# A change to a kernel

A Trainium2 kernel in raw Bass. Each change is traced through the code before it is run; then its result is given, and at the end why.

## The inputs

From the reference program:

~~~python
kernel_name = 'mk_recurrent_d1_jaxref_r8_95ae8a'
_drawn_inputs = setup_inputs
def setup_inputs(seed: int=0):
    np.random.seed(seed)
    _w = jnp.asarray
    def _L0_attn_setup():
        import jax, jax.numpy as jnp
        import numpy as np
        D_MODEL, N_HEADS, LATENT, ROPE = (512, 128, 64, 64)
        HEAD_DIM = D_MODEL // N_HEADS
        B, S = (2, 128)
        key = jax.random.key(seed)
        ks = jax.random.split(key, 9)
        def w(k, i, o):
            return jax.random.normal(k, (i, o), dtype=jnp.float32) * (1.0 / np.sqrt(i))
        return {'x': jax.random.normal(ks[0], (B, S, D_MODEL), dtype=jnp.float32), 'Wq_down': w(ks[1], D_MODEL, LATENT), 'Wq_up': w(ks[2], LATENT, N_HEADS * HEAD_DIM), 'Wq_rope': w(ks[3], D_MODEL, N_HEADS * ROPE), 'Wkv_down': w(ks[4], D_MODEL, LATENT), 'Wk_up': w(ks[5], LATENT, N_HEADS * HEAD_DIM), 'Wv_up': w(ks[6], LATENT, N_HEADS * HEAD_DIM), 'Wk_rope': w(ks[7], D_MODEL, ROPE), 'Wo': w(ks[8], N_HEADS * HEAD_DIM, D_MODEL)}
    _L0_attn_in = _L0_attn_setup()
    def _L0_ffn_setup():
        import jax, jax.numpy as jnp
        import numpy as np
        LORA_SCALING = 1.0 / 2.0
        def _qlora_linear(x, wq, A, B):
            w = jnp.tile(wq, (1, 4))
            base = x @ w.T
            lora = x @ A.T @ B.T
            return base + lora * LORA_SCALING
        key = jax.random.key(seed)
        ks = jax.random.split(key, 10)
        d, h, r = (512, 1376, 2)
        return {'x': jax.random.normal(ks[0], (16, 1, d), dtype=jnp.float32), 'w1q': jax.random.normal(ks[1], (h, d // 4), dtype=jnp.float32) * 0.02, 'a1': jax.random.normal(ks[2], (r, d), dtype=jnp.float32) * 0.02, 'b1': jax.random.normal(ks[3], (h, r), dtype=jnp.float32) * 0.02, 'w3q': jax.random.normal(ks[4], (h, d // 4), dtype=jnp.float32) * 0.02, 'a3': jax.random.normal(ks[5], (r, d), dtype=jnp.float32) * 0.02, 'b3': jax.random.normal(ks[6], (h, r), dtype=jnp.float32) * 0.02, 'w2q': jax.random.normal(ks[7], (d, h // 4), dtype=jnp.float32) * 0.02, 'a2': jax.random.normal(ks[8], (r, h), dtype=jnp.float32) * 0.02, 'b2': jax.random.normal(ks[9], (d, r), dtype=jnp.float32) * 0.02}
    _L0_ffn_in = _L0_ffn_setup()
    _d = {'L0_attn_x': _L0_attn_in['x'], 'L0_attn_Wq_down': _L0_attn_in['Wq_down'], 'L0_attn_Wq_up': _L0_attn_in['Wq_up'], 'L0_attn_Wq_rope': _L0_attn_in['Wq_rope'], 'L0_attn_Wkv_down': _L0_attn_in['Wkv_down'], 'L0_attn_Wk_up': _L0_attn_in['Wk_up'], 'L0_attn_Wv_up': _L0_attn_in['Wv_up'], 'L0_attn_Wk_rope': _L0_attn_in['Wk_rope'], 'L0_attn_Wo': _L0_attn_in['Wo'], 'L0_ffn_w1q': _L0_ffn_in['w1q'], 'L0_ffn_a1': _L0_ffn_in['a1'], 'L0_ffn_b1': _L0_ffn_in['b1'], 'L0_ffn_w3q': _L0_ffn_in['w3q'], 'L0_ffn_a3': _L0_ffn_in['a3'], 'L0_ffn_b3': _L0_ffn_in['b3'], 'L0_ffn_w2q': _L0_ffn_in['w2q'], 'L0_ffn_a2': _L0_ffn_in['a2'], 'L0_ffn_b2': _L0_ffn_in['b2']}
    _x0 = _d['L0_attn_x']
    _d['L0_attn_x'] = jax.random.normal(jax.random.fold_in(jax.random.key(seed), 1), (8, 256, 512), dtype=_x0.dtype)
    del _x0
    return _d
def setup_inputs(seed=0):
    import zlib
    import numpy as np
    out = dict(_drawn_inputs(seed))
    spreads = {}
    factors = {}
    for name, (base, spread) in spreads.items():
        noise = np.random.default_rng([zlib.crc32(name.encode()), seed]).standard_normal(out[name].shape)
        drawn = base * np.exp(spread * noise) if base else spread * noise
        out[name] = jnp.asarray(drawn.astype(out[name].dtype))
    for name, factor in factors.items():
        out[name] = (out[name] * factor).astype(out[name].dtype)
    return out
~~~

## The kernel

This version passes the check below. Parts that the changes do not touch are left out, as marked.

~~~python
import concourse.bass as bass
from concourse import mybir
from contextlib import ExitStack
F32 = mybir.dt.float32
F32R = mybir.dt.float32r
F16 = mybir.dt.float16
BF16 = mybir.dt.bfloat16
ALU = mybir.AluOpType
ACT = mybir.ActivationFunctionType
AX = mybir.AxisListType
B, S, D = 8, 256, 512
T = B * S
H, HD, LAT, ROPE = 128, 4, 64, 64
KD = D // 128
GH, SH = 16, 4
G, NS = H // GH, GH // SH
PH = 2
G2 = H // (PH * NS)
NBP = B // 2
NT = G2 * NBP
# ... lines 21 to 25 left out
CH = 512
NC = T // CH
# ... lines 28 to 32 left out
SPLIT_FROM = 2 * NS
# ... lines 34 to 36 left out
def region(nc, offset, *tensors):
    ctx = ExitStack()
    with ctx:
        if offset:
            ctx.enter_context(nc.sbuf_tensor(f"below_{tensors[0][0]}", [128, offset // 4], F32))
        return [ctx.enter_context(nc.sbuf_tensor(name, shape, dt)) for name, shape, dt in tensors]
# ... lines 43 to 51 left out
class AttentionSemaphores:
    def __init__(self, sem, ct_lo, w_ready):
        self.ct_lo, self.w_ready = ct_lo, w_ready
        self.proj_done = sem("proj_done")
        self.ct_in = [sem(f"ct_in{s}") for s in range(NS)]
# ... lines 57 to 63 stand in the diff
    eng.wait_ge(semaphore, value)
    eng.sem_inc(passed, 1)
# ... lines 66 to 85 left out
def attn_ffn_layer(nc, x, wq_down, wq_up, wq_rope, wkv_down, wk_up, wv_up, wk_rope, wo,
                   w1qT, a1T, b1T, w3qT, a3T, b3T, w2qT, a2T, b2T, out):
    v_dram = nc.dram_tensor("v_scratch", [T, H * HD], F32, kind="Internal").ap()
    c_dram = nc.dram_tensor("c_scratch", [2, H * HD, T], F32, kind="Internal").ap()
    s_dram = nc.dram_tensor("s_scratch", [128, T], F32, kind="Internal").ap()
# ... lines 91 to 95 left out
    with top:
        def sb(ctx, name, shape, dt=F32):
            return ctx.enter_context(nc.sbuf_tensor(name, shape, dt))
        def sem(name):
            return top.enter_context(nc.semaphore(name))
        passed = sem("passed")
# ... lines 102 to 109 left out
        at_sems = AttentionSemaphores(sem, ct_lo, w_ready)
# ... lines 111 to 118 left out
        with room:
# ... lines 120 to 131 left out
            first = project_inputs(nc, sb, sem, passed, x_tok, wq_down, wkv_down, wk_rope, a1T, a3T, wv_up, wq_up, wk_up, v_dram, c_dram, s_dram,
# ... lines 133 to 170 left out
def project_inputs(nc, sb, sem, passed, x_tok, wq_down, wkv_down, wk_rope, a1T, a3T, wv_up, wq_up, wk_up, v_dram, c_dram, s_dram,
# ... lines 172 to 177 left out
    with ctx:
# ... lines 179 to 227 left out
        def wait_tile(eng, u):
            done = sum(by_vector(v) == by_vector(u) for v in range(u + 1))
# ... lines 230 to 372 left out
        def vector(dve):
            steps = [0]
# ... lines 375 to 398 left out
            def normalise(c):
                for i in range(NTL):
                    n = c * NTL + i
                    wait(dve, transposed, (c - 2) * NTL + i + 1)
                    if i == 0:
                        wait(dve, xs_step, 3 * (c - 1))
                    nc.vector.tensor_scalar(xn[c % 2][:, i, :], x_in[:, n, :], mv[:, n, 0:1], rs[:, 3, n:n + 1],
                                            ALU.subtract, ALU.mult).then_inc(pre.xn_ready, 1)
# ... lines 407 to 526 left out
def attention(nc, sb, sem, at_sems, passed, xh, xl, kc, krlh, c_in, probs, w_stage, wh, wl, wq_rope, w_staged, w_hi,
              w_ready, ident, unit, pf, pw, v_dram, c_dram, o_dram, stored, c_loaded, ct_hi, ct_lo, pre, store_tile, empty_tile, raise_up):
    KC = 64 + 3 * HD * PH
    STEPS = NBP * NS
    ctx = ExitStack()
    with ctx:
# ... lines 533 to 541 left out
        o_sb = sb(ctx, "o_sb", [128, 2, S])
# ... lines 543 to 549 left out
        pj = ctx.enter_context(nc.psum_tensor("pj", [128, 2 * S], F32))
# ... lines 551 to 556 stand in the diff
        FILLS = 3 * (NS + 1)
        proj_done = at_sems.proj_done
        qh_done = sem("qh_done")
        ql_done = at_sems.ql_done
        s2_in = [sem(f"s2_in{s}") for s in range(NS)]
        ct_in = at_sems.ct_in
# ... lines 563 to 567 left out
        mrow_in = at_sems.mrow_in
# ... lines 569 to 575 stand in the diff
        av_done = at_sems.av_done
        o_evac = at_sems.o_evac
        o_stored = at_sems.o_stored
        class At:
            def __init__(self, g, first, last):
                self.g, self.first, self.last = g, first, last
            def live(self, k):
                return (k >= 0 or not self.first) and (k < STEPS or not self.last)
            def step(self, k):
                return self.g * STEPS + k
            def turn(self, k):
                return self.g * NBP + k // NS
            def split(self, k):
# ... lines 589 to 594 stand in the diff
                body(at, k)
                head(eng, k)
            with eng.Fori(1, G2 - 1) as g:
                at = At(g, False, False)
                for k in range(STEPS):
# ... lines 600 to 604 left out
        def load_content(sp, at, k, heads=PH):
            s, u, bp = k % NS, at.step(k), (k // NS) % NBP
# ... lines 607 to 627 left out
        def sync(sp, head, tail):
# ... lines 629 to 633 left out
            def load_v(at, k):
                bp = (k // NS) % NBP
                if at.live(k - 2 * NS):
                    hold(sp, passed, vx_ready, at.step(k) - NS)
                if at.first:
                    tiles_stored(sp, stored, range(NE * bp + 8, NE * bp + 12))
                sp.dma_start(v_it[:, bp % 2, :, :],
                             v_dram[bp * CH:(bp + 1) * CH, bass.ds(at.g * (PH * NS * HD), PH * NS * HD)]
                             .rearrange("(n p) d -> p n d", p=128)).then_inc(v_loaded, 16)
            def next_content(at, k):
                bp = (k // NS + 1) % NBP
# ... lines 645 to 658 stand in the diff
            def body(at, k):
                if at.live(k) and k < STEPS:
                    if k % NS == 0:
                        if k or not at.first:
                            content_split(sp, at, k)
                        load_v(at, k)
                        if at.live(k + NS):
                            next_content(at, k)
                    if k > 1 or not at.first:
                        load_content(sp, at, k)
                if at.live(k - 1) and k <= STEPS:
                    copy_queries(at, k - 1)
                if at.first:
# ... lines 672 to 681 stand in the diff
                    if k in (14, 15):
                        stage_w(at.g + 1, k - 12, NS * at.g + k - 9)
            groups(sp, body, head, tail)
        def gpsimd(pool, head, tail):
# ... lines 686 to 688 left out
            def body(at, k):
                s, u = k % NS, at.step(k)
                if at.live(k) and k < STEPS:
                    if at.first and k < 2:
                        pads(k + 2)
                        pool.wait_ge(slot_zeroed, k + 3)
# ... lines 695 to 705 stand in the diff
                        hold(pool, passed, exp_done, 2 * u - 7)
                        hold(pool, passed, av_done, u - 7)
                        nc.gpsimd.tensor_copy(pw[:, s, 0, 0], pf[:, 2]).then_inc(hi_done[0][1], 1)
                    for kt in range(1 if odd else 2):
                        hold(pool, passed, hi_done[kt][odd], n)
                        nc.gpsimd.tensor_tensor(pw[:, s, kt, 1], pf[:, 2 * odd + kt], pw[:, s, kt, 0],
                                                ALU.subtract).then_inc(lo_done[kt][odd], 1)
# ... lines 713 to 716 left out
            def whole(at, k):
# ... lines 718 to 728 left out
                nc.gpsimd.tensor_copy(va1[:, s, :, :, lo:lo + HD], v[1]).then_inc(vx_ready, 1)
            def planes(at, k):
                first = 5 * (at.turn(k) - SPLIT_FROM // NS)
                hold(pool, passed, v_loaded, 16 * (at.turn(k) + 1))
                left = v_it[:, (k // NS) % 2].rearrange("p n d -> p (n d)")
                for n in range(3):
                    nc.gpsimd.tensor_copy(vt[:, n, :], left).then_inc(v_step, 1)
                    hold(pool, passed, v_step, first + 2 * n + 1)
# ... lines 737 to 742 stand in the diff
                for b in range(2):
                    for n in range(3):
                        ins = nc.gpsimd.tensor_copy(kept[:, b, n, :, :, :, HD * b:HD * b + HD], planes_of[:, b, n])
                        if n == 2:
                            ins.then_inc(vx_ready, 2)
            def refill(g, s):
                hold(pool, passed, w_hi, g * NS + s + 1)
# ... lines 750 to 767 left out
        def scalar(act, head, tail):
# ... lines 769 to 771 left out
            def body(at, k):
# ... lines 773 to 778 left out
                if at.live(k - 1) and k <= STEPS:
                    act.wait_ge(proj_done, at.step(k))
                    if at.first and k <= NS:
                        act.wait_ge(slot_zeroed, k)
                    for e in range(PH):
                        nc.scalar.activation(slot1[0:64, (k - 1) % NS, e, :, :],
                                             bank(k - 1)[64 * e:64 * e + 64, :].rearrange("p (a n) -> p a n", a=2),
                                             ACT.Copy).then_inc(qh_done, 1)
# ... lines 787 to 791 left out
                if at.first and k == NS:
                    nc.scalar.activation(unit[:, :], ident[:, :], ACT.Copy).then_inc(unit_ready, 1)
                if at.last and s == 0:
                    tail(act, k, True)
# ... lines 796 to 802 stand in the diff
                    if ending:
                        max_row(at, k - 3, sx[0:16, 0, 0:128])
                    p = (k - 3) // 2
                    act.wait_ge(mrow_ready, at.g * (STEPS // 2) + p + 1)
                    act.dma_start(slot1[KC:KC + 1, 2 * (p % 2):2 * (p % 2) + 2, :, :, :].bitcast(F32),
# ... lines 808 to 826 stand in the diff
                nc.scalar.activation(mrow[:, p % 2, :], row, ACT.Copy, bias=-SHIFT).then_inc(mrow_ready, 1)
            def exponentials(at, k, kt):
                v = at.step(k)
                if at.split(k):
                    dst = pf[:, 2 * (k % 2) + kt]
                    if at.first and k == SPLIT_FROM:
                        tiles_stored(act, stored, range(NC * NE))
                    if not at.first or k >= SPLIT_FROM + 2:
                        act.wait_ge(lo_done[kt][k % 2], at.pairs(k) - 1)
                else:
                    dst = probs[:, k % NS, kt]
                    if kt == 0 and at.live(k - NS):
                        act.wait_ge(av_done, v - 3)
                act.wait_ge(st_done, 2 * v + kt + 1)
                nc.scalar.activation(dst, st[:, kt], ACT.Exp, scale=SCALE).then_inc(exp_done, 1)
            def rounded(at, k):
                v = at.step(k)
                act.wait_ge(av_done, v - 3)
                odd = k % 2
                for kt in (1,) if odd else (0, 1):
                    act.wait_ge(exp_done, 2 * v + kt + 1)
                    nc.scalar.activation(pw[:, k % NS, kt, 0], pf[:, 2 * odd + kt], ACT.Copy).then_inc(hi_done[kt][odd], 1)
            def refill(g, s):
                act.wait_ge(w_staged[s % 2], 32 * g + 16 * (s // 2) + 16)
                nc.scalar.activation(wh[:, s], w_stage[:, s % 2], ACT.Copy).then_inc(w_hi, 1)
            groups(act, body, head, tail)
        def vector(dve, head, tail):
            def content_lo(parity, t):
                c = content[parity % 2]
                dve.wait_ge(ct_hi, t + 1)
                nc.vector.tensor_tensor(c[:, 0:4:3, :], twice(c_in), c[:, 1:3, :], ALU.subtract).then_inc(ct_lo, 1)
            def remainder(at, k):
                dve.wait_ge(hi_done[1][1], at.pairs(k))
                nc.vector.tensor_tensor(pw[:, k % NS, 1, 1], pf[:, 3], pw[:, k % NS, 1, 0],
                                        ALU.subtract).then_inc(lo_done[1][1], 1)
            def maxima(at, k, half):
                p, i = (k // 2) % 2, k % 2
                dve.wait_ge(smax_done, 2 * at.step(k) + half + 1)
                lo = 8 * i + 4 * half
                nc.vector.tensor_reduce(mx[:, p, lo:lo + 4], sx[:, :, :].rearrange("p a (b k) -> p (a b) k", b=2),
# ... lines 867 to 874 stand in the diff
                        dve.wait_ge(qh_done, 2 * at.step(k) + e - 1)
# ... lines 876 to 878 left out
                    if k % NS == 0:
                        if at.first:
                            head(dve, k, True)
# ... lines 882 to 908 stand in the diff
                            for e in range(PH):
                                j = 32 * (PH * h + e)
                                if part is None:
                                    v_part, p = (va0, va1)[kt][:, s, h, e, :], probs[:, s, kt, h, e * S:(e + 1) * S]
                                else:
                                    v_part, p = vb[:, s, 2 * h + kt, e, :], pw[:, s, kt, part, h, e * S:(e + 1) * S]
                                m = NV if part is None and kt else NL
                                last = nc.tensor.matmul(ob[j:j + m, s // 2, :], v_part, p,
                                                        start=(s % 2 == 0 and kt == 0 and not part),
                                                        stop=(s % 2 == 1 and kt == 1 and part != 0), tile_position=(0, j))
# ... lines 919 to 926 stand in the diff
                    if at.first and k == 2:
                        pe.wait_ge(unit_ready, 1)
                    last = nc.tensor.matmul(row, mx[:, (k // 2) % 2, :], unit[:, :], start=True, stop=True)
                last.then_inc(mt_done, 1)
            def scores(at, k, kt):
                s, v = k % NS, at.step(k)
                b = 2 * ((k // NS) % NBP)
                if kt == 0:
                    pe.wait_ge(s2_in[s], 16 * (at.turn(k) + 1))
                if kt == 0 and k % 2 == 0:
# ... lines 937 to 939 left out
                    pe.wait_ge(mrow_in[s // 2], 16 * (at.turn(k) + 1))
                if at.live(k - 1):
                    pe.wait_ge(exp_done, 2 * v - 1 + kt)
# ... lines 943 to 948 left out
            def row_scores(at, k, half):
# ... lines 950 to 952 left out
                if not half:
                    pe.wait_ge(qh_done, 2 * v + 2)
                    pe.wait_ge(ct_in[s], 64 * (at.turn(k) + 1))
# ... lines 956 to 961 left out
            def project(at, k):
# ... lines 963 to 966 left out
                if at.first and k == 1:
                    pe.wait_ge(pre.krl_done, NC)
                    pe.wait_ge(pre.lora_raw_done, NC)
# ... lines 970 to 978 stand in the diff
                                                start=(c == 0 and n == 0), stop=(c == KD - 1 and n == 2))
                last.then_inc(proj_done, 1)
            def body(at, k):
                if at.first:
                    for n in LATE.get(k, ()):
                        raise_up(pe, NC - 1, n)
                if at.last and k >= STEPS:
                    drain(at, k)
                    return
# ... lines 988 to 1023 stand in the diff
           w2qT, a2T, b2T, out_tok):
    NR = len(FR)
    NI = CH // 128
    MT = 11
    LR = 4 * RANK + 4
    PIECE = (32, 32, FR[2] - 64)
    x_raw, = region(nc, 32768, ("x_raw", [128, KD, T], F32))
    x_raw_h, = region(nc, 0, ("x_raw_h", [128, KD, T], F32))
# ... lines 1032 to 1036 left out
    den, num = region(nc, AT_W + 4096, ("den", [128, KD, CH], F32), ("num", [128, KD, CH], F32))
    s_raw, sh = region(nc, AT_P, ("s_raw", [128, T], F32), ("sh", [128, T], F32R))
    sl, = region(nc, AT_P, ("sl", [128, T], F32R))
    hh, hl, zh = region(nc, AT_KC, ("hh", [128, NR, CH], F32R), ("hl", [128, NR, CH], F32R), ("zh", [128, CH], F32R))
    hid, hsum, gate, gt, res = region(nc, AT_SLOTS, ("hid", [128, NR, 4, CH], F32), ("hsum", [128, 2, CH], F32),
                                      ("gate", [128, 2, CH], F32), ("gt", [128, 2, CH], F32), ("res", [128, 2, CH], F32))
    spare_tile, = region(nc, AT_CIN - 2048, ("spare_tile", [128, CH], F32))
# ... lines 1044 to 1093 left out
    r_stored = sem("r_stored")
# ... lines 1095 to 1101 stand in the diff
    ol_done = sem("ol_done")
# ... lines 1103 to 1120 left out
    def ending(c):
# ... lines 1122 to 1129 left out
    def spread_den(sp, c):
        for kt in range(KD):
            sp.dma_start(den[:, kt, :], r_dram[c % 2, 32 * kt:32 * kt + 32, :].unsqueeze(1).broadcast_to([32, HD, CH])
                         ).then_inc(den_spread, 16)
    def load_num(sp, c):
        for kt in range(KD):
# ... lines 1136 to 1153 stand in the diff
                     .rearrange("g e q r n -> (g e q) r n")).then_inc(loaded, 16)
# ... lines 1155 to 1161 stand in the diff
            sp.dma_start(s_raw[:, cs], s_dram[:, cs]).then_inc(s_loaded[c], 16)
# ... lines 1163 to 1175 left out
        if k in (5, 9):
            w = (k - 5) // 4
            src = (w1qT, w3qT)[w]
            raw = x_raw[:, :, w * CH:(w + 1) * CH]
# ... lines 1180 to 1182 left out
                         src[:, 3 * FB + 256:3 * FB + 320].rearrange("p (j f) -> p j f", j=2)).then_inc(w13_loaded[w], 16)
# ... lines 1184 to 1190 stand in the diff
            store_recip(sp, 0)
        if k == 13:
            sp.wait_ge(at_sems.proj_done, projected(11))
# ... lines 1194 to 1207 left out
                sp.dma_start(b2_raw[row:row + 3 * RANK], blocks(b2T).unsqueeze(0).broadcast_to([3, RANK, 4, 128])).then_inc(b2_loaded, 16)
# ... lines 1209 to 1230 stand in the diff
    def sync_rest(sp):
        def chunk(c):
            def load_xt(i):
                sp.dma_start(xt[:, i % 2, :], x_tok[:, c * NI + i, :]).then_inc(xt_loaded[i % 2], 16)
            wait(sp, res_done, c * NI)
# ... lines 1236 to 1249 stand in the diff
                    for half in range(2):
# ... lines 1251 to 1254 left out
                sp.wait_ge(res_done, c * NI + i + 1)
# ... lines 1256 to 1270 stand in the diff
            sp.wait_ge(out_stored[i], 16 * (NC * NI // 2 + i))
    def pool_tail(pool, k):
        if k == 0:
            pool.wait_ge(at_sems.w_ready, NS * G2)
            nc.gpsimd.memset(b13_raw[:, :], 0.0).then_inc(b_zero, 1)
        if k in (4, 8):
            w = k // 4 - 1
            pool.wait_ge(at_sems.proj_done, projected(4 * w + 3))
            nc.gpsimd.memset(x_raw[:, :, w * CH + FB:w * CH + 384], 0.0).then_inc(pad_zero, 1)
        if k == 6:
            pool.wait_ge(at_sems.av_done, NS * (NT - NBP))
# ... lines 1282 to 1287 left out
    def pool_rest(pool):
        def summed(c, n):
# ... lines 1290 to 1292 left out
            if n >= KD:
                pool.wait_ge(num_done, c * 2 * KD + n - KD + 1)
            pool.wait_ge(loaded, 16 * (earlier + 1))
            nc.gpsimd.tensor_tensor(num[:, n % KD, :], num[:, n % KD, :], tile, ALU.add).then_inc(num_done, 1)
        def normalise(c, kt):
            if kt == 0:
                pool.wait_ge(den_spread, (c + 1) * 16 * KD)
            pool.wait_ge(num_done, (2 * c + 1) * KD + kt + 1)
            nc.gpsimd.tensor_tensor(num[:, kt, :], num[:, kt, :], den[:, kt, :], ALU.mult).then_inc(on_done, 1)
# ... lines 1302 to 1317 stand in the diff
            normalise(0, kt)
        for c in range(NC):
            chunk(c)
    def weight_o_hi(act, n):
        act.wait_ge(wo_loaded, 16)
        nc.scalar.activation(woh[:, 2 * n:2 * n + 2, :], wo_raw[:, 2 * n:2 * n + 2, :], ACT.Copy).then_inc(wo_hi, 1)
    def act_tail(act, k, waiting=False):
        if waiting:
            if k == 16:
                weight_o_hi(act, 1)
                act.wait_ge(w2_loaded, 16 * NR)
                for r in range(NR):
                    nc.scalar.activation(blocks(w2h[0:FR[r], r, :]), w2_raw[r][0:FR[r]], ACT.Copy).then_inc(w2_hi, 1)
                act.wait_ge(b2_loaded, 16 * 4)
                for landed in at_sems.ct_in:
                    act.wait_ge(landed, 64 * NT)
                nc.scalar.activation(hh[:, 0, :], b2_raw, ACT.Copy, scale=0.5).then_inc(b2_hi, 1)
# ... lines 1335 to 1354 left out
    def act_rest(act):
        def hi_part(c, r):
# ... lines 1357 to 1362 left out
            nc.scalar.activation(hh[0:n, r, :], hsum[0:n, 1, :], ACT.Copy).then_inc(hh_done, 1)
        def output_hi(c, kt):
            act.wait_ge(on_done, c * KD + kt + 1)
            nc.scalar.activation(oh[:, c % 2, kt, :], num[:, kt, :], ACT.Copy).then_inc(oh_done, 1)
        def chunk(c):
            for m in range(MT):
# ... lines 1369 to 1373 left out
                    wait(act, hid_done, c * MT)
# ... lines 1375 to 1382 stand in the diff
                act.wait_ge(y_done, c * NI + i + 1)
# ... lines 1384 to 1404 left out
    def vector_tail(dve, k, waiting=False):
# ... lines 1406 to 1437 left out
        if k == 18:
            dve.wait_ge(den_loaded, 32)
            nc.vector.reciprocal(den1[1][:, :], den1[1][:, :]).then_inc(recip, 1)
# ... lines 1441 to 1447 stand in the diff
        def lo_part(c, r):
# ... lines 1449 to 1452 left out
            nc.vector.tensor_tensor(hl[0:n, r, :], hsum[0:n, 1, :], hh[0:n, r, :],
                                    ALU.subtract).then_inc(hl_done, 1)
        def add_block(c, r, j):
            n = FR[r]
            step = (c * NR + r) * 3 + j
            dve.wait_ge(hid_done, c * MT + min(4 * r + j, MT - 1) + 1)
            if j > 1:
                dve.wait_ge(hs_step, step - 1)
# ... lines 1461 to 1478 left out
        def chunk(c):
            for m in range(MT):
# ... lines 1481 to 1486 left out
                product = nc.vector.tensor_tensor(hid[0:n, r, j, :], up[m % 4][0:n, :], gate[0:n, m % 2, :], ALU.mult)
                if r == 2:
                    lo = 32 * j
                    product = nc.vector.tensor_tensor(hid[lo:lo + PIECE[j], r, 3, :], up[m % 4][96:96 + PIECE[j], :],
                                                      gate[96:96 + PIECE[j], m % 2, :], ALU.mult)
                product.then_inc(hid_done, 1)
                if j == 1 and r == 1:
# ... lines 1494 to 1501 stand in the diff
                add_block(c, 2, j)
# ... lines 1503 to 1505 left out
            nc.vector.tensor_copy(zh[:, :], zp[:, :]).then_inc(zh_done, 1)
# ... lines 1507 to 1513 stand in the diff
                if ending(c) and i == NI - 1:
# ... lines 1515 to 1529 left out
    def wide(pe, c, m, both=(0, 1)):
        cs = slice(c * CH, (c + 1) * CH)
        r, j = m // 4, m % 4
        for w in both:
            dst, done = ((gp, gate_done), (up, up_done))[w]
# ... lines 1535 to 1548 left out
    def tensor_rest(pe):
        def chunk(c):
            cs = slice(c * CH, (c + 1) * CH)
            banks = (gp, gate_done), (up, up_done)
            def narrow(m):
                r, j = m // 4, m % 4
                for w, (dst, done) in enumerate(banks):
# ... lines 1556 to 1559 left out
                    if j < 2:
                        last.then_inc(done, 1)
            def bank_free(m):
                if m >= 4:
                    pe.wait_ge(hid_done, c * MT + m - 3)
                elif m < 2:
                    wait(pe, hid_done, c * MT)
# ... lines 1567 to 1573 stand in the diff
                    pe.wait_ge(a2_done, 2)
# ... lines 1575 to 1671 left out
        elif name in ("Wq_up", "Wk_up"):
# ... lines 1673 to 1685 left out
~~~

## The check

Each version is built for the chip and then run in the instruction-level simulator with its race detector on. The run must end, and the outputs must be finite and agree with the reference within bounds. A version can fail by a data race, a semaphore race, a deadlock, NaN or inf, wrong values, a read of memory that it has not written, or a refusal by the build. The simulator fills memory that was never written with NaN and refuses most reads of bytes that still belong to an earlier tile.

## Change 1, to the kernel above

~~~diff
--- before.py
+++ after.py
@@ -57,7 +57,8 @@
         self.st_done = sem("st_done")
         self.av_done = sem("av_done")
         self.o_evac = sem("o_evac")
-        self.o_stored = sem("o_stored")
+        self.o_stored = [sem(f"o_stored{q}") for q in range(2)]
+        self.lo_done = [[sem(f"lo_done{kt}{odd}") for odd in range(2)] for kt in range(2)]
         self.ql_done = sem("ql_done")
         self.mrow_in = [sem(f"mrow_in{i}") for i in range(2)]
 def hold(eng, passed, semaphore, value):
@@ -551,6 +552,8 @@
         ob = ctx.enter_context(nc.psum_tensor("ob", [128, 2, S], F32))
         def bank(k):
             return ob[:, :, :].rearrange("p a n -> p (a n)") if k % 2 else pj[:, :]
+        def row_place(k):
+            return ob[0:16, 1 - (k - 1) // 2 % 2, 0:128]
         slot_zeroed = sem("slot_zeroed")
         k1_filled = sem("k1_filled")
         vx_filled = sem("vx_filled")
@@ -569,7 +572,7 @@
         st_done = at_sems.st_done
         exp_done = sem("exp_done")
         hi_done = [[sem(f"hi_done{kt}{odd}") for odd in range(2)] for kt in range(2)]
-        lo_done = [[sem(f"lo_done{kt}{odd}") for odd in range(2)] for kt in range(2)]
+        lo_done = at_sems.lo_done
         v_step = sem("v_step")
         v_loaded = sem("v_loaded")
         vx_ready = sem("vx_ready")
@@ -589,6 +592,8 @@
                 return k < 0 if self.last else k >= SPLIT_FROM or not self.first
             def pairs(self, k):
                 return self.g * (STEPS // 2) + (k - SPLIT_FROM) // 2 + 1
+            def pair(self, k):
+                return self.g * (STEPS // 2) + k // 2
         def groups(eng, body, head, tail):
             at = At(0, True, False)
             for k in range(STEPS):
@@ -645,14 +650,14 @@
                 if at.first and bp:
                     tiles_stored(sp, stored, range(NE * bp, NE * bp + 8))
                 load_c(sp, c_dram, c_in, at.g if bp else at.g + 1, bp, c_loaded)
-            def store_o(at, k, pieces=(0, 1, 2, 3)):
-                bp = (k // NS) % NBP
+            def store_o(at, k):
+                bp, q = (k // NS) % NBP, (k // 2) % 2
                 g = at.g if k >= 0 else at.g - 1
-                hold(sp, passed, o_evac, at.turn(k) + 1)
-                for h, q in ((n // 2, n % 2) for n in pieces):
+                hold(sp, passed, o_evac, at.pair(k) + 1)
+                for h in range(2):
                     b = 2 * bp + h
                     sp.dma_start(o_dram[bass.ds(g, 1), :, q, :, b * S:(b + 1) * S].rearrange("a e p n -> (a e) p n"),
-                                 o_sb[64 * h:64 * h + 64, q, :]).then_inc(o_stored, 16)
+                                 o_sb[64 * h:64 * h + 64, q, :]).then_inc(o_stored[q], 16)
             def stage_w(g, s, ready):
                 hold(sp, passed, w_ready, ready)
                 load_w(sp, w_stage, wq_rope, g, s, w_staged)
@@ -672,10 +677,10 @@
                     for n in LATE.get(k, ()):
                         store_tile(sp, NC - 1, n)
                 if at.last and k > STEPS:
-                    if k in (STEPS + 1, STEPS + 6):
-                        store_o(at, k - 6 if k == STEPS + 1 else k - 7)
-                elif k % NS and at.live(k - k % NS - 5):
-                    store_o(at, k - k % NS - 5, ((), (0,), (1, 2), (3,))[k % NS])
+                    if k < STEPS + 5:
+                        store_o(at, 2 * k - 26)
+                elif k % 2 and at.live(k - 9):
+                    store_o(at, k - 9)
                 if not at.last:
                     if k in (1, 2):
                         stage_w(at.g + 1, k - 1, NS * at.g + k + 2)
@@ -695,11 +700,12 @@
                         pool.wait_ge(k1_filled, k + 3)
                 if at.live(k - 4) and k - 4 < STEPS:
                     kk = k - 4
-                    if at.split(kk):
-                        if s == 1:
-                            planes(at, kk - 1)
-                    else:
+                    if not at.split(kk):
                         whole(at, kk)
+                if s == 2 and at.live(k - 6) and at.split(k - 6):
+                    planes(at, k - 6)
+                if s == 3 and at.live(k - 7) and at.split(k - 7):
+                    kept_planes(at, k - 7)
                 if at.live(k - 4) and at.split(k - 4):
                     odd, n = k % 2, at.pairs(k - 4)
                     if odd:
@@ -737,6 +743,7 @@
                     if n < 2:
                         nc.gpsimd.tensor_tensor(left, left, vt[:, n, :], ALU.subtract).then_inc(v_step, 1)
                         hold(pool, passed, v_step, first + 2 * n + 2)
+            def kept_planes(at, k):
                 hold(pool, passed, av_done, at.step(k))
                 planes_of = vt[:, :, :].rearrange("p l (n e a b r) -> p b l a n e r", e=PH, a=2, b=2, r=HD)
                 kept = vb[:, :, :, :, 2:NL].rearrange("p (a b) n e (l c) -> p b l a n e c", b=2, l=3)
@@ -796,7 +803,7 @@
                 ending = at.last and k > STEPS
                 rows = k % 2 and at.live(k - 3) and (not ending or k == STEPS + 1)
                 if rows and not ending:
-                    max_row(at, k - 3, ob[0:16, 1, 0:128])
+                    max_row(at, k - 3, row_place(k))
                 if at.live(k - 4) and k - 4 < STEPS:
                     exponentials(at, k - 4, 0)
                 if rows:
@@ -808,19 +815,25 @@
                                   mrow[:, p % 2, :].bitcast(F32)).then_inc(mrow_in[p % 2], 16)
                 if at.live(k - 4) and k - 4 < STEPS:
                     exponentials(at, k - 4, 1)
-                    if at.split(k - 4):
-                        rounded(at, k - 4)
+                if ending:
+                    if k < STEPS + 5:
+                        evacuate(at, 2 * k - 24)
+                elif k % 2 == 0 and at.live(k - 8):
+                    evacuate(at, k - 8)
+                if at.live(k - 4) and k - 4 < STEPS and at.split(k - 4):
+                    rounded(at, k - 4)
                 if s == (2 if at.first and k < NS else 1) and k < STEPS and at.live(k + NS):
                     content_hi(k // NS + 1, at.turn(k) + 1)
-                if s == 0 and at.live(k - 5):
-                    act.wait_ge(av_done, at.step(k) - 4)
-                    if at.live(k - 5 - NS):
-                        act.wait_ge(o_stored, 64 * at.turn(k - 5))
-                    nc.scalar.activation(o_sb[:, :, :], ob[:, :, :], ACT.Copy).then_inc(o_evac, 1)
                 if k in (13, 14, 15) and not at.last:
                     refill(at.g + 1, k - 13)
                 if k == 0 and not at.first:
                     refill(at.g, 3)
+            def evacuate(at, k):
+                q = (k // 2) % 2
+                act.wait_ge(av_done, at.step(k) + 2)
+                if at.live(k - NS):
+                    act.wait_ge(o_stored[q], 32 * at.turn(k))
+                nc.scalar.activation(o_sb[:, q, :], ob[:, q, :], ACT.Copy).then_inc(o_evac, 1)
             def max_row(at, k, row):
                 p = k // 2
                 act.wait_ge(mt_done, at.g * (STEPS // 2) + p + 1)
@@ -867,8 +880,8 @@
                                         axis=AX.X, op=ALU.max).then_inc(red_done, 1)
             def body(at, k):
                 split = k % 2 == 0 and at.live(k - 5) and at.split(k - 5)
-                if split and k % NS == 0:
-                    remainder(at, k - 5)
+                if k % NS == (3 if at.first and k < NS else 2) and k < STEPS and at.live(k - k % NS + NS):
+                    content_lo(k // NS + 1, at.turn(k) + 1)
                 if at.live(k - 1) and k <= STEPS:
                     s = (k - 1) % NS
                     for e in range(PH):
@@ -882,27 +895,30 @@
                         if at.last:
                             tail(dve, k, True)
                     maxima(at, k - 1, 0)
-                    if split and k % NS == 2:
+                    if split:
                         remainder(at, k - 5)
-                    if k % NS == 3 and k < STEPS and at.live(k + 1):
-                        content_lo(k // NS + 1, at.turn(k) + 1)
                     maxima(at, k - 1, 1)
             groups(dve, body, head, tail)
         def tensor(pe, head, tail):
-            def values(at, k, steps=1):
-                s, v = k % NS, at.step(k)
-                if steps:
-                    pe.wait_ge(exp_done, 2 * (v + steps))
-                    pe.wait_ge(vx_ready, v + steps)
-                    if at.split(k):
-                        for done in lo_done[0] + lo_done[1]:
-                            pe.wait_ge(done, at.pairs(k + steps - 1))
+            def product(at, k):
+                v = at.step(k)
+                pe.wait_ge(exp_done, 2 * (v + 2))
+                if at.split(k):
+                    pe.wait_ge(vx_ready, NS * (at.turn(k) + 1))
+                    for done in lo_done[0] + lo_done[1]:
+                        pe.wait_ge(done, at.pairs(k))
+                else:
+                    pe.wait_ge(vx_ready, v + 2)
                 if at.first and k == 0:
                     pe.wait_ge(vx_filled, FILLS)
-                if at.last and k == 3 * NS:
-                    pe.wait_ge(o_evac, at.turn(k))
-                elif s == 0:
+                if at.last and k > 2 * NS:
+                    pe.wait_ge(o_evac, at.pair(k))
+                else:
                     pe.wait_ge(ql_done, 2 * v + 4 * NS)
+                for i in range(2):
+                    values(at, k + i)
+            def values(at, k):
+                s = k % NS
                 for kt in range(2):
                     for part in range(2) if at.split(k) else (None,):
                         for h in range(2):
@@ -919,8 +935,8 @@
                 last.then_inc(av_done, 1)
             def transpose_maxima(at, k, row):
                 pe.wait_ge(red_done, 2 * at.step(k) + 4)
-                if k % NS and k < 3 * NS and (k > NS or not at.first):
-                    pe.wait_ge(o_evac, at.turn(k))
+                if not (at.last and k + 3 > STEPS) and at.live(k - 6):
+                    pe.wait_ge(o_evac, at.pair(k - 6) + 1)
                 if at.first and k == 0:
                     last = nc.tensor.transpose(row, mx[:, 0, :].bitcast(F32), ident[:, :])
                 else:
@@ -970,9 +986,7 @@
                 if k % 2 and at.live(k - 3):
                     pe.wait_ge(mrow_ready, at.g * (STEPS // 2) + (k - 1) // 2)
                 for c in range(KD):
-                    if c == 2 and k % NS == 0 and at.live(k - 2 * NS) and at.split(k - 2 * NS):
-                        turn(at, k - 2 * NS)
-                    if c == KD - 1 and at.live(k - 1):
+                    if c == (KD - 1 if k % 2 or not at.live(k - 2 * NS) else KD - 2) and at.live(k - 1):
                         row_scores(at, k - 1, 1)
                     for n, (w, xx) in enumerate(((wh, xh), (wh, xl), (wl, xh))):
                         last = nc.tensor.matmul(bank(k), w[:, s, c, :], xx[:, c, ts],
@@ -988,36 +1002,32 @@
                 if at.live(k - 4):
                     scores(at, k - 4, 0)
                 if k % 2 and at.live(k - 3):
-                    transpose_maxima(at, k - 3, ob[0:16, 1, 0:128])
+                    transpose_maxima(at, k - 3, row_place(k))
                 if at.live(k - 4):
                     scores(at, k - 4, 1)
                 if at.live(k - 1):
                     row_scores(at, k - 1, 0)
-                if k % NS == 0 and at.live(k - 2 * NS) and not at.split(k - 2 * NS):
-                    turn(at, k - 2 * NS)
+                if k % 2 == 0 and at.live(k - 2 * NS):
+                    product(at, k - 2 * NS)
                 project(at, k)
-            def turn(at, k):
-                for i in range(NS):
-                    values(at, k + i, 0 if i else NS)
             def drain(at, k):
                 if k == STEPS:
                     for kt in range(2):
                         scores(at, 12, kt)
                     row_scores(at, 15, 0)
-                    turn(at, 8)
+                    product(at, 8)
                     row_scores(at, 15, 1)
                     for kt in range(2):
                         scores(at, 13, kt)
                     transpose_maxima(at, 14, sx[0:16, 0, 0:128])
-                    values(at, 12)
+                    product(at, 10)
                 if k == STEPS + 1:
-                    values(at, 13)
+                    product(at, 12)
                 if k in (STEPS + 2, STEPS + 3):
                     for kt in range(2):
                         scores(at, k - 4, kt)
                 if k == STEPS + 3:
-                    values(at, 14)
-                    values(at, 15)
+                    product(at, 14)
             groups(pe, body, head, tail)
         return sync, gpsimd, scalar, vector, tensor, kx, first_content
 def finish(nc, sb, at_sems, passed, sem, x_tok, xh, xl, lora, lora_raw, mk, ident, stored, s_dram, o_dram, r_dram, wo, w1qT, b1T, w3qT, b3T,
@@ -1095,7 +1105,7 @@
     den_spread = sem("den_spread")
     num_loaded = sem("num_loaded")
     num_done = sem("num_done")
-    part_loaded = [sem(f"part_loaded{i}") for i in range(KD + 3)]
+    part_loaded = [sem(f"part_loaded{i}") for i in range(5)]
     xt_loaded = [sem(f"xt_loaded{i}") for i in range(2)]
     on_done = sem("on_done")
     oh_done = sem("oh_done")
@@ -1136,18 +1146,20 @@
             sp.dma_start(num[:, kt, :],
                          o_dram[4 * kt:4 * kt + 4, :, :, 2:NV, c * CH:(c + 1) * CH]
                          .rearrange("g e q r n -> (g e q) r n")).then_inc(num_loaded, 16)
-    x_tile, xl_tile = x_raw_h[:, 3, 3 * CH:], x_raw[:, 3, 3 * CH:]
+    x_tile = x_raw_h[:, 3, 3 * CH:]
     def num_part(c, n):
+        if n < KD:
+            return den[:, n, :], part_loaded[0], KD * c + KD - 1
         if c == 0:
-            if n < KD:
-                return den[:, n, :], part_loaded[n], 0
-            return ((x_tile, part_loaded[KD], 0), (xl_tile, part_loaded[KD + 1], 0))[n % 2][:2] + ((n - KD) // 2,)
-        if n % 2:
-            return spare_tile[:, :], part_loaded[KD + 2], (c - 1) * KD + n // 2
-        return x_tile, part_loaded[KD], 2 + (c - 1) * KD + n // 2
+            tile = (0, 1, 2, 0)[n - KD]
+            return (x_tile, hh[:, 1, :].bitcast(F32), hh[:, 2, :].bitcast(F32))[tile], part_loaded[1 + tile], int(n == 2 * KD - 1)
+        i = n % 2
+        return (x_tile, spare_tile[:, :])[i], part_loaded[1 + 3 * i], (0 if i else 2) + 2 * (c - 1) + (n - KD) // 2
     def load_num_part(sp, c, n):
         tile, loaded, _ = num_part(c, n)
-        if n >= (KD + 2 if c == 0 else 2):
+        if c == 0 and n == 2 * KD - 1:
+            sp.wait_ge(num_done, KD + 1)
+        if c and n >= KD + 2:
             sp.wait_ge(num_done, c * 2 * KD + n - 1)
         kt, row = n % KD, NV + 2 * HD * (n // KD)
         sp.dma_start(tile, o_dram[4 * kt:4 * kt + 4, :, :, row:row + 2 * HD, c * CH:(c + 1) * CH]
@@ -1155,7 +1167,8 @@
     def sync_tail(sp, k):
         if k == 5:
             tiles_stored(sp, stored, range(NC * NE))
-            sp.wait_ge(at_sems.av_done, NS * (NT - NBP))
+            for done in at_sems.lo_done[0] + at_sems.lo_done[1]:
+                sp.wait_ge(done, (NS * (NT - NBP) - SPLIT_FROM) // 2)
         if k in (5, 6, 8, 9):
             c = (5, 6, 8, 9).index(k)
             cs = slice(c * CH, (c + 1) * CH)
@@ -1184,7 +1197,8 @@
             sp.dma_start(raw[:, 2, 352:352 + PIECE[2]], src[:, 3 * FB + 320:4 * FB]).then_inc(w13_loaded[w], 16)
         if k == 11:
             sp.wait_ge(at_sems.ct_lo, NT)
-            sp.wait_ge(at_sems.o_stored, 64 * (NT - 3))
+            for q in range(2):
+                sp.wait_ge(at_sems.o_stored[q], 32 * (NT - 3))
             load_den(sp, 0)
         if k == 14:
             sp.wait_ge(recip, 1)
@@ -1209,22 +1223,24 @@
         if k == 16:
             sp.wait_ge(at_sems.proj_done, projected(15))
             load_num(sp, 0)
-            for n in range(KD + 2):
+            for n in range(KD + 1):
                 load_num_part(sp, 0, n)
             for landed in at_sems.ct_in:
                 sp.wait_ge(landed, 64 * NT)
+            for n in (KD + 1, KD + 2):
+                load_num_part(sp, 0, n)
             for row in (0, 32):
                 sp.dma_start(lora[64 + row:64 + row + LR, :].bitcast(F32), lora[row:row + LR, :].bitcast(F32)).then_inc(lora_copied, 16)
         if k == 17:
             sp.wait_ge(at_sems.mrow_in[1], 16 * NT)
-            sp.wait_ge(at_sems.o_stored, 64 * (NT - 2))
+            for q in range(2):
+                sp.wait_ge(at_sems.o_stored[q], 32 * (NT - 2))
             load_den(sp, 1)
         if k == 18:
             sp.wait_ge(num_done, KD)
             sp.wait_ge(r_stored, 16)
             spread_den(sp, 0)
-            for n in range(KD + 2, 2 * KD):
-                load_num_part(sp, 0, n)
+            load_num_part(sp, 0, 2 * KD - 1)
         if k == 19:
             sp.wait_ge(recip, 2)
             store_recip(sp, 1)
@@ -1236,14 +1252,17 @@
             load_xt(0)
             load_xt(1)
             if c + 1 < NC:
+                sp.wait_ge(on_done, (c + 1) * KD)
+                for n in range(KD + 2):
+                    load_num_part(sp, c + 1, n)
                 sp.wait_ge(r_stored, 16 * (c + 2))
-                sp.wait_ge(on_done, (c + 1) * KD)
-                spread_den(sp, c + 1)
                 if c + 2 < NC:
                     load_den(sp, c + 2)
                 sp.wait_ge(ol_done, (c + 1) * KD)
                 load_num(sp, c + 1)
-                for n in range(2):
+                sp.wait_ge(num_done, (2 * c + 3) * KD)
+                spread_den(sp, c + 1)
+                for n in range(KD + 2, 2 * KD):
                     load_num_part(sp, c + 1, n)
             for i in range(NI):
                 if ending(c) and i == NI - 1:
@@ -1256,15 +1275,13 @@
                 sp.dma_start(out_tok[:, c * NI + i, :], res[:, i % 2, :]).then_inc(out_stored[i % 2], 16)
                 if i + 2 < NI:
                     load_xt(i + 2)
-                if c + 1 < NC and i + 1 < NI:
-                    for n in range(2 * i + 2, 2 * i + 4):
-                        load_num_part(sp, c + 1, n)
                 if i == 1 and c + 2 < NC:
                     sp.wait_ge(recip, c + 3)
                     sp.wait_ge(den_spread, (c + 1) * 16 * KD)
                     store_recip(sp, c + 2)
         sp.wait_ge(at_sems.av_done, NS * NT)
-        sp.wait_ge(at_sems.o_stored, 64 * NT)
+        for q in range(2):
+            sp.wait_ge(at_sems.o_stored[q], 32 * NT)
         for c in range(NC):
             chunk(c)
         for i in range(2):
@@ -1302,16 +1319,16 @@
         def chunk(c):
             for i in range(NI):
                 if c + 1 < NC:
-                    for n in (2 * i, 2 * i + 1):
+                    for n in (range(KD + 2), (KD + 2, KD + 3), (), ())[i]:
                         summed(c + 1, n)
                 if ending(c) and i == NI - 1:
                     break
                 pool.wait_ge(xt_loaded[i % 2], 16 * (c * (NI // 2) + i // 2 + 1))
                 pool.wait_ge(prod_done, c * NI + i + 1)
                 nc.gpsimd.tensor_tensor(res[:, i % 2, :], res[:, i % 2, :], xt[:, i % 2, :], ALU.add).then_inc(res_done, 1)
-            if c + 1 < NC:
-                for kt in range(KD):
-                    normalise(c + 1, kt)
+                if c + 1 < NC and i > 1:
+                    for kt in (0, 1) if i == 2 else (2, 3):
+                        normalise(c + 1, kt)
         for n in range(2 * KD):
             summed(0, n)
         for kt in range(KD):
@@ -1375,8 +1392,8 @@
                 nc.scalar.activation(gate[:, m % 2, :], gp[m % 4][:, :], ACT.Silu).then_inc(silu_done, 1)
                 if m % 4 == 0 and r > 0:
                     hi_part(c, r - 1)
-                if m in (8, 9):
-                    for kt in (0, 1) if m == 8 else (2, 3):
+                if m in (4, 5):
+                    for kt in (0, 1) if m == 4 else (2, 3):
                         output_hi(c, kt)
             hi_part(c, NR - 1)
             for i in range(NI):
@@ -1441,7 +1458,6 @@
             dve.wait_ge(b2_hi, 1)
             nc.vector.tensor_scalar(b2_raw, b2_raw, mk[:, 6:7], None, ALU.mult).then_inc(b2_masked, 1)
             dve.wait_ge(b2_masked, 1)
-            dve.wait_ge(num_done, 2 * KD)
             nc.vector.scalar_tensor_tensor(out=blocks(b2), in0=blocks(hh[:, 0, :]), scalar=mk[:, 7:8], in1=b2_raw,
                                            op0=ALU.mult, op1=ALU.add).then_inc(b2_done, 1)
     def vector_rest(dve):
@@ -1494,8 +1510,8 @@
                     lo_part(c, 0)
                 if j >= 1 and r < 2:
                     add_block(c, r, j)
-                if m in (9, 10):
-                    for kt in (0, 1) if m == 9 else (2, 3):
+                if m in (5, 6):
+                    for kt in (0, 1) if m == 5 else (2, 3):
                         output_lo(c, kt)
             lo_part(c, 1)
             for j in range(1, 4):
@@ -1507,7 +1523,8 @@
             dve.wait_ge(zh_done, c + 1)
             wait(dve, y_done, c * NI)
             if starting(c):
-                dve.wait_ge(at_sems.o_stored, 64 * NT)
+                for q in range(2):
+                    dve.wait_ge(at_sems.o_stored[q], 32 * NT)
             nc.vector.scalar_tensor_tensor(out=z[:, :], in0=zh[:, :], scalar=mk[:, 4:5], in1=zp[:, :],
                                            op0=ALU.mult, op1=ALU.add).then_inc(z_done, 1)
             for i in range(NI):
@@ -1567,7 +1584,7 @@
                 else:
                     wait(pe, prod_done, c * NI)
                 if starting(c) and m == 3:
-                    pe.wait_ge(at_sems.o_evac, NT)
+                    pe.wait_ge(at_sems.o_evac, 2 * NT)
             def low_rank():
                 pe.wait_ge(hid_done, (c + 1) * MT)
                 if starting(c):
~~~

### Trace

1. The hunks in diff order.
- Semaphores: `o_stored` splits into two by q; `lo_done` moves to `at_sems`.
- `row_place(k)` alternates the transpose row between the two halves of `ob`. `pair(k)` counts pairs.
- SP: `store_o` now stores one pair (two DMAs), on odd k or at 17..20.
- Pool: `planes` moves to s == 2 and `kept_planes` to s == 3.
- ACT: `evacuate` runs per pair, before `rounded`; the old turn evacuation goes.
- DVE: `content_lo` moves earlier and `remainder` goes between the maxima.
- PE: `product` replaces `turn`, in the body and in `drain`.
- Finish: `num_part` tiles become `den`, `x_tile`, `hh[:, 1]`, `hh[:, 2]` and `spare_tile`, on five semaphores.
- Tail waits use the new counts; sync and pool chunk loops are reordered; `output_hi` and `output_lo` move to m = 4,5 and 5,6; one `num_done` wait is removed.

2. Constants. G = 128/16 = 8, NS = 16/4 = 4, G2 = 128/(2*4) = 16, NBP = 4, NT = 64, STEPS = 16. `values` adds one to `av_done` per step, so its final total is 16*16 = 256 = NS*NT. `o_evac` should reach 2*NT = 128, two pairs per turn.

3. First trips of the new pipeline. PE at k = 8 runs `product(at, 0)`, giving `av_done` 2. ACT at k = 8 runs `evacuate(at, 0)`, which waits for step(0)+2 = 2. SP at k = 9 runs `store_o(at, 0)`, which waits for `o_evac` pair(0)+1 = 1. PE at k = 9 transposes with k = 6 and waits for pair(0)+1 = 1. The counts agree.

4. Can the row transpose destroy an unevacuated product? At k = 9 the row sits in half 1-(8//2)%2 = 1, and the pair of product(0) is half 0, already evacuated by the `o_evac` wait. At k = 11 it is half 0; the wait is pair(2)+1 = 2, so half 1 has left too. Product(4), which follows at k = 12, starts afresh with `start` at s % 2 == 0. This place closes.

5. Middle group, reuse of `o_sb`. `evacuate(at, k)` waits for `o_stored[q]` at 32*turn(k). Each turn adds two DMAs of 16 to each q, so 32*turn means every earlier turn of that half is stored. The total is exact, so partial completions cannot fill it.

6. Last group on SP. Odd k up to 15 store pairs 0, 2, 4, 6 at k = 9, 11, 13, 15. For k = 17, 18, 19, 20, `2 * k - 26` gives 8, 10, 12, 14. That covers each pair once. The tail waits of 32*(NT-3) at k = 11 and 32*(NT-2) at k = 17 need turns 0 and 1 of this group, which are issued by k = 11 and k = 15.

7. Last group on PE. `drain` runs product(8) and product(10) at k = 16, product(12) at 17 and product(14) at 19. Product(10) waits for `o_evac` pair(10) = 15*8+5 = 125, met by `evacuate(at, 8)` at ACT k = 16. Product(12) waits for 126, met by evacuate(10). Product(14) waits for 127, met by evacuate(12). After product(14) `av_done` is 256, and nothing adds more.

8. Last group on ACT. At k = 16, `ending = at.last and k > STEPS` is false, so `elif k % 2 == 0 and at.live(k - 8)` evacuates pair 8. For k > 16 the code is `if k < STEPS + 5: evacuate(at, 2 * k - 24)`. By hand: k = 17 gives 10, k = 18 gives 12, k = 19 gives 14, k = 20 gives 16. The last of these pairs does not exist. SP needs four trips (8 to 14), but ACT needs only three after k = 16, and both use the same bound.

9. Does the call at k = 20 really wait? `evacuate(at, 16)` executes `act.wait_ge(av_done, at.step(k) + 2)`, with step(16) = 15*16+16 = 256, so the threshold is 258. The count stops at 256 by step 7. This is a direct `wait_ge`, with no live test in front of it.

10. Is ACT's body reached with k = 20? The loop line for the last group is left out. The removed code evacuated the final turn under `if s == 0 and at.live(k - 5)`, with `at.step(k) - 4`. At k = 16 that is turn 2 of the group, so only k = 20 gives the last turn and its `av_done` of 256. The passing kernel's `o_evac` wait of NT needs that trip, and the removed lines stood in the same body after the same exponentials. SP's removed `STEPS + 6` trip also shows that the range extends to 22. No printed line adds a return.

11. What follows for ACT? Its queue is in order, so `act_rest` never begins: no silu, no `output_hi`, no `oh_done`. DVE in `vector_rest` and PE behind it then stall, and SP stalls in chunk 0 on `ol_done`.

12. Finish, `num_part` counts. For c = 0, n = 4 and 7 use `x_tile` on `part_loaded[1]` (earlier 0 and 1); n = 5, 6 use indices 2 and 3. For c = 1, n = 4, 6 give 2, 3 on `x_tile` and n = 5, 7 give 0, 1 on index 4. These agree with the issue order. The `den` parts wait for all four loads.

13. Is `hh[:, 1]` overwritten while Pool reads it? `hi_part(0, 1)` comes at m = 8, after `output_hi` at m = 4,5 has waited for `on_done`, which follows all of `summed(0, n)`. Its loads follow the `ct_in` wait of 64*NT. `spread_den(c + 1)` waits for `num_done` (2c+3)*KD, when the `den` parts have been added. Placement of `b2`, whose `num_done` wait went, is left out.

14. Pool's `break` on `ending(c)` stands before `normalise`; `ending` is left out, so nothing is concluded from it.

15. Weighing: the finding of steps 8 to 10 holds on every schedule, as a threshold of 258 against a final 256. The other traced hand-offs closed, and the unseen aliases stay open without evidence of a fault. The forecast is a deadlock with ACT waiting on `av_done` at k = 20.

Verdict before the run: it deadlocks (chance of passing: 4 in 100).

### Result

The version deadlocked.

~~~text
DeadlockException: Deadlock detected!
simulate(): machine quiescent with 29 timeline(s) still parked — deadlock:
  core 0 I-1307: parked on SemWait { wait: SyncWait { sync_type: semaphore, id: 237, ant_name: Some("ol_done"), wait_mode: sem_ge_imm, wait_value: Some(4), wait_reg: None }, receive_overhead_ns: 0 }
  core 0 I-2185: parked on SemWait { wait: SyncWait { sync_type: semaphore, id: 226, ant_name: Some("num_loaded"), wait_mode: sem_ge_imm, wait_value: Some(128), wait_reg: None }, receive_overhead_ns: 8 }
  core 0 I-3502: parked on SemWait { wait: SyncWait { sync_type: semaphore, id: 127, ant_name: Some("av_done"), wait_mode: sem_ge_imm, wait_value: Some(258), wait_reg: None }, receive_overhead_ns: 4 }
  core 0 I-4665: parked on SemWait { wait: SyncWait { sync_type: semaphore, id: 240, ant_name: Some("silu_done"), wait_mode: sem_ge_imm, wait_value: Some(1), wait_reg: None }, receive_overhead_ns: 11 }
  core 0 I-8327: parked on SemWait { wait: SyncWait { sync_type: semaphore, id: 241, ant_name: Some("hid_done"), wait_mode: sem_ge_imm, wait_value: Some(1), wait_reg: None }, receive_overhead_ns: 29 }
[cut]
~~~

## Trying a fix

Steps 8 to 10 found this: I-3502, parked on `av_done` at 258, is the call `evacuate(at, 16)` at k = 20. The `silu_done`, `hid_done`, `ol_done` and `num_loaded` waits follow from it, as step 11 largely foretold. The list is cut. ACT's bound has to end at k = 19.

~~~diff
--- before.py
+++ after.py
@@ -817,5 +817,5 @@
                     exponentials(at, k - 4, 1)
                 if ending:
-                    if k < STEPS + 5:
+                    if k < STEPS + 4:
                         evacuate(at, 2 * k - 24)
                 elif k % 2 == 0 and at.live(k - 8):
~~~

ACT now evacuates pairs 10, 12 and 14 at k = 17, 18 and 19, so `o_evac` still ends at 128 and the highest `av_done` threshold is 256. SP had already reached the `ol_done` wait, behind its final `o_stored` waits, so the stores need no change. The remaining risk is the finish: `output_hi` moved to m = 4, and the places of `oh`, `ol` and `b2` are left out. The printed loads and sums of the later chunks count out. Chance of passing: 82 in 100.

The patched version passed the check.

The run confirms that ending the evacuations at k = 19 removes the deadlock, and that the later chunks and the moved `output_hi` pass the check; the patched version was not run on a chip. The patch cures the fault. It gives up no part of the change, since the dropped call had no pair to evacuate. A test `2 * k - 24 < STEPS` at the call would serve equally.

## Why change 1 failed

The deciding rule comes from the code's arithmetic: a `wait_ge` above the final count is never met, whatever the schedule.

Before the change, evacuation ran once per turn under `if s == 0 and at.live(k - 5)`, with the threshold `at.step(k) - 4`, so the last trip asked for exactly the final count.

A chip would hang too (not run); the Trainium skill's page on debugging hangs lists an unsatisfiable semaphore wait as a usual cause.

The trace in hindsight. The forecast was right, by the real cause. Steps 8 and 9 decided it and hold. Step 10 rested on the left-out loop line of the last group; its inference, from the removed evacuation and the removed `STEPS + 6` store, is confirmed by the parked ACT wait. Step 11 named the stalls on SP, DVE and PE but not the one on Pool, which follows from SP's. The patched version settles for the simulator the doubts left open in steps 13 and 14, the placement of `b2` and Pool's `break` before `normalise`. The trace named no second fault, and the run showed none.

To carry over. When an evacuation or store is rescheduled, list each engine's drain trips by hand and compare the last trip's wait threshold with the producer's final count. Two engines one step apart in the pipeline need not share the same loop bound.
